# A change to a kernel

A Trainium2 kernel in raw Bass. Each change is traced through the code before it is run; then its result is given, and at the end why.

## The inputs

From the reference program:

~~~python
kernel_name = 'mk_gnn_ffn_d2_gnn_r32_1cc710'
~~~

The reference program's inputs, by name, type and shape:

~~~text
x: float32 [3125, 256]
src: int32 [50000]
dst: int32 [50000]
edge_weight: float32 [50000]
L0_gnn_weight: float32 [256, 256]
L0_gnn_bias: float32 [256]
L0_ffn_W_gat: float32 [256, 16]
L0_ffn_att_src: float32 [4, 4]
L0_ffn_att_dst: float32 [4, 4]
L0_ffn_b_gat: float32 [16]
L0_ffn_ln_gamma: float32 [16]
L0_ffn_ln_beta: float32 [16]
L0_ffn_W1: float32 [4, 256, 512]
L0_ffn_b1: float32 [4, 512]
L0_ffn_W2: float32 [4, 512, 256]
L0_ffn_b2: float32 [4, 256]
L0_ffn_edge_index: int32 [2, 32768]
L1_gnn_W1: float32 [256, 256]
L1_gnn_as1: float32 [4, 64]
L1_gnn_ad1: float32 [4, 64]
L1_gnn_b1: float32 [256]
L1_gnn_W2: float32 [256, 256]
L1_gnn_as2: float32 [4, 64]
L1_gnn_ad2: float32 [4, 64]
L1_gnn_b2: float32 [256]
L1_gnn_WN: float32 [256, 256]
L1_gnn_asN: float32 [4, 64]
L1_gnn_adN: float32 [4, 64]
L1_gnn_bN: float32 [256]
L1_ffn_Wr: float32 [256, 8]
L1_ffn_br: float32 [8]
L1_ffn_W1: float32 [8, 256, 512]
L1_ffn_b1: float32 [8, 512]
L1_ffn_W2: float32 [8, 512, 256]
L1_ffn_b2: float32 [8, 256]
L1_ffn_gamma: float32 [256]
L1_ffn_beta: float32 [256]
~~~

## The kernel

This version passes the check below. Parts that the changes do not touch are left out, as marked.

~~~python
from contextlib import ExitStack
from types import SimpleNamespace
import concourse.bass as bass
from concourse import mybir
P = 128
N = 3125
D = 256
E = 50000
EG = 32768
NT = (N + P - 1) // P
LAST = N - (NT - 1) * P
ET = 4
CH = ET * P
F = 512
COPIES = 8
GN = 5
# ... lines 17 to 30 left out
class Chain:
    def __init__(self, eng, sem):
        self.eng, self.sem, self.n, self.base, self.i, self.per = eng, sem, 0, 0, None, 0
    def enter(self, i, per):
        self.i, self.per, self.base, self.n = i, per, self.base + self.n, 0
    def leave(self, trips):
        assert self.n == self.per, (self.n, self.per)
        self.i, self.base, self.n = None, self.base + self.per * trips, 0
    def next(self, ins):
        ins.then_inc(self.sem, 1)
        self.n += 1
        at = self.base + self.n
        self.eng.wait_ge(self.sem, at if self.i is None else self.i * self.per + at)
def setup(nc, block, m, x_in):
    made, loaded, zeroed, iotas = m.sem("const_made"), m.sem("x_loaded"), m.sem("x_zeroed"), m.sem("iota_made")
    steps = m.sem("setup_steps")
    @block.gpsimd
    def _(pool):
        nc.gpsimd.memset(m.ident[:, :], 0.0).then_inc(made, 1)
        nc.gpsimd.memset(m.before[:, :], 1.0).then_inc(made, 1)
# ... lines 51 to 53 left out
        pool.wait_ge(made, 2)
        nc.gpsimd.affine_select(out=m.ident[:, :], in_=m.ident[:, :], compare_op=ALU.not_equal, fill=1.0, base=0,
                                pattern=[[-1, P]], channel_multiplier=1).then_inc(made, 1)
        nc.gpsimd.affine_select(out=m.before[:, :], in_=m.before[:, :], compare_op=ALU.is_gt, fill=0.0, base=0,
                                pattern=[[1, P]], channel_multiplier=-1).then_inc(made, 1)
        pool.wait_ge(made, 4)
# ... lines 60 to 79 left out
def sort_edges(nc, block, m, name, key_in, val_in, w_in, nch, rec_dram, rec, bucket):
# ... lines 81 to 83 left out
    assert pf * fc == edges and fc % COPIES == 0
    ncol = nch * ET
    dummy = P * ncol
    half = COPIES // 2
    trips = fc // COPIES
    loaded, cleared, rec_filled, passed = (m.sem(f"{name}_{s}") for s in ("loaded", "cleared", "recfilled", "passed"))
    steps, ends, sums, placed, staged, back = (m.sem(f"{name}_{s}") for s in ("steps", "ends", "sums", "placed", "staged", "back"))
    sent = [m.dma_sem(f"{name}_sent{s}") for s in range(2)]
    key, hi, val = m.sort_key[:, 0:fc], m.sort_hi[:, 0:fc], m.sort_val[:, 0:fc]
    w, lo_f, val_f = m.sort_w[:, 0:fc], m.sort_lo_f[:, 0:fc], m.sort_val_f[:, 0:fc]
    lo_i, place, row = m.sort_lo[:, 0:fc], m.sort_place[:, 0:fc], m.sort_row[:, 0:fc]
# ... lines 95 to 98 left out
    total, nchunk, cend, add = small[:, 3, 0:NT], small[:, 4, 0:NT], small[:, 5, 0:NT], small[:, 6, 0:NT]
    total_i = m.sort_small_i[:, :]
    ps_before, ps_total = m.psum[0][:, 0:NT], m.psum[0][:, 64:64 + NT]
    parts = m.work[:, 0:COPIES * 3 * ncol].rearrange("p (k c) -> p k c", k=COPIES)
    @block.sync
    def _(sp):
# ... lines 105 to 107 left out
        if w_in is not None:
            sp.dma_start(w[0:pf, :], w_in.rearrange("(p f) -> p f", f=fc)).then_inc(loaded, 16)
        for k in range(COPIES):
            sp.dma_start(rec_dram[k][0:dummy, :].rearrange("(p c) k -> p (c k)", p=P), m.work[:, 0:3 * ncol]).then_inc(rec_filled, 16)
        for s in range(2):
            sp.wait_ge(sent[s], trips * half * 16)
        for k in range(COPIES):
            sp.dma_start(parts[:, k, :], rec_dram[k][0:dummy, :].rearrange("(p c) k -> p (c k)", p=P)).then_inc(back, 16)
    @block.tensor
    def _(pe):
        pe.wait_ge(ends, 1)
        nc.tensor.matmul(ps_before, m.before[:, :], own, start=True, stop=True)
        nc.tensor.matmul(ps_total, m.ones[:, :], own, start=True, stop=True).then_inc(sums, 1)
    @block.vector
    def _(dve):
        chain = Chain(dve, steps)
        nc.vector.memset(key, NT * P)
        nc.vector.memset(val, 0)
        nc.vector.memset(w, 0.0)
        nc.vector.memset(prev, 0.0)
        nc.vector.memset(m.work[:, 0:3 * ncol], 0.0).then_inc(cleared, 1)
        dve.wait_ge(cleared, 1)
        dve.wait_ge(loaded, 48 if w_in is not None else 32)
        nc.vector.tensor_scalar(lo_i, key, P - 1, None, ALU.bitwise_and)
        chain.next(nc.vector.tensor_scalar(place, key, 7, None, ALU.logical_shift_right))
        chain.next(nc.vector.tensor_copy(hi, place))
        chain.next(nc.vector.tensor_tensor(mask, hi.unsqueeze(1).to_broadcast([P, NT, fc]),
                                           m.iota[:, 0:NT].unsqueeze(2).to_broadcast([P, NT, fc]), ALU.is_equal))
        dve.wait_ge(rec_filled, 16 * COPIES)
        flat = m.work[:, 10000:15000].bitcast(BF16)[:, 0:NT * fc]
        chain.next(nc.vector.tensor_tensor_scan(m.work[:, 0:NT * fc], m.ones[:, 0:1].to_broadcast([P, NT * fc]), flat,
                                                0.0, ALU.mult, ALU.add))
        chain.next(nc.vector.tensor_copy(cum, count[:, :, fc - 1]))
        nc.vector.tensor_copy(prev[:, 1:NT], cum[:, 0:NT - 1]).then_inc(placed, 1)
        dve.wait_ge(placed, 1)
        nc.vector.tensor_tensor(own, cum, prev[:, 0:NT], ALU.subtract).then_inc(ends, 1)
        dve.wait_ge(sums, 1)
        chain.next(nc.vector.tensor_scalar(total, ps_total, float(CH - 1), None, ALU.add))
        chain.next(nc.vector.tensor_copy(total_i, total))
        chain.next(nc.vector.tensor_scalar(total_i, total_i, 9, None, ALU.logical_shift_right))
        chain.next(nc.vector.tensor_copy(nchunk, total_i))
        chain.next(nc.vector.tensor_tensor_scan(cend, m.ones[:, 0:NT], nchunk, 0.0, ALU.mult, ALU.add))
        chain.next(nc.vector.tensor_tensor(add, cend, nchunk, ALU.subtract))
        chain.next(nc.vector.scalar_tensor_tensor(add, add, float(CH), ps_before, ALU.mult, ALU.add))
        chain.next(nc.vector.tensor_tensor(add, add, prev[:, 0:NT], ALU.subtract))
        chain.next(nc.vector.tensor_scalar(add, add, -1.0, None, ALU.add))
        chain.next(nc.vector.tensor_tensor(count, count, add.unsqueeze(2).to_broadcast([P, NT, fc]), ALU.add))
        chain.next(nc.vector.tensor_tensor(count, count, mask, ALU.mult))
        chain.next(nc.vector.tensor_reduce(hi, count.rearrange("p b f -> p f b"), AX.X, ALU.add))
        chain.next(nc.vector.tensor_copy(place, hi))
        nc.vector.tensor_scalar(m.sort_hi2[:, 0:fc], key, float(NT * P), m.dummy[:, 0:1] if nch == NCH else m.dummy[:, 1:2], ALU.is_ge, ALU.mult)
        chain.next(nc.vector.tensor_scalar(row, place, P - 1, None, ALU.bitwise_and))
        chain.next(nc.vector.tensor_scalar(place, place, 7, None, ALU.logical_shift_right))
        chain.next(nc.vector.scalar_tensor_tensor(hi, row, float(ncol), place, ALU.mult, ALU.add))
        chain.next(nc.vector.tensor_tensor(row, hi, m.sort_hi2[:, 0:fc], ALU.add))
        cmp = m.work[:, 0:NT * nch].rearrange("p (c b) -> p c b", b=NT)
        chain.next(nc.vector.tensor_tensor(cmp, cend.unsqueeze(1).to_broadcast([P, nch, NT]),
                                           m.iotac[:, 0:nch].unsqueeze(2).to_broadcast([P, nch, NT]), ALU.is_le))
        chain.next(nc.vector.tensor_reduce(m.sort_hi2[:, 0:nch], cmp, AX.X, ALU.add))
# ... lines 167 to 179 stand in the diff
        chain.next(nc.vector.tensor_copy(m.small[:, 0:1], m.ones[:, 0:1]))
        for k in range(0, COPIES, 4):
            chain.next(nc.vector.tensor_tensor(parts[:, k, :], parts[:, k, :], parts[:, k + 2, :], ALU.add))
        chain.next(nc.vector.tensor_tensor(rec, parts[:, 0, :], parts[:, 4, :], ALU.add))
        low = rec.rearrange("p (c k) -> p c k", k=3)[:, :, 0]
        chain.next(nc.vector.tensor_scalar(low, low, -1.0, None, ALU.add))
    @block.gpsimd
    def _(pool):
        pool.wait_ge(rec_filled, 16 * COPIES)
        with pool.Fori(0, trips) as i:
            for s in range(2):
                pool.wait_ge(staged, i * 2 + s + 1)
                pool.sem_inc(passed, 1)
                for f in range(half):
                    nc.gpsimd.indirect_dma_start(
                        out=rec_dram[s * half + f], out_offset=bass.IndirectOffsetOnAxis(ap=m.stage_row[s][:, f:f + 1], axis=0),
                        in_=m.stage_rec[s][:, f, :], in_offset=None).then_inc(sent[s], 16)
def norm_rows(nc, block, m, name, src, dst, tiles=NT):
    steps, var_ready, std_ready = m.sem(f"{name}_steps"), m.sem(f"{name}_var"), m.sem(f"{name}_std")
    square = m.work[:, 0:tiles * D].rearrange("p (t d) -> p t d", t=tiles)
    mean, var, std = (m.stats[:, k, 0:tiles] for k in range(3))
    def wide(a):
        return a.unsqueeze(2).to_broadcast([P, tiles, D])
    @block.vector
    def _(dve):
        chain = Chain(dve, steps)
        chain.next(nc.vector.tensor_reduce(mean, src, AX.X, ALU.add))
        chain.next(nc.vector.tensor_scalar(mean, mean, 1.0 / D, None, ALU.mult))
        chain.next(nc.vector.tensor_tensor(dst, src, wide(mean), ALU.subtract))
        chain.next(nc.vector.tensor_tensor(square, dst, dst, ALU.mult))
        chain.next(nc.vector.tensor_reduce(var, square, AX.X, ALU.add))
        nc.vector.tensor_scalar(var, var, 1.0 / D, LN_EPS, ALU.mult, ALU.add).then_inc(var_ready, 1)
        dve.wait_ge(std_ready, 1)
        chain.next(nc.vector.reciprocal(std, std))
        chain.next(nc.vector.tensor_tensor(dst, dst, wide(std), ALU.mult))
    @block.scalar
    def _(act):
        act.wait_ge(var_ready, 1)
        nc.scalar.activation(std, var, ACT.Sqrt).then_inc(std_ready, 1)
def project(nc, block, m, name, w_in, width, src, table, att_src=None, att_dst=None, keep_t=None):
    dh = width // HEADS
    rw = width + 2 * HEADS if att_src is not None else width
    staged, turned, turned_sb, done, taken, rows, stored, w_loaded, mult = (
        m.sem(f"{name}_{s}") for s in ("staged", "turned", "turnedsb", "done", "taken", "rows", "stored", "wloaded", "mult"))
    xs, xt = m.slot_x, m.slot_xt
    TB = 3
    ps_t = [m.psum[j % TB][:, 0:2 * P].rearrange("p (k n) -> p k n", k=2) for j in range(GN)]
    ps_h = [m.psum[TB + j][:, 0:width] for j in range(GN)]
    wt = m.w_mat[:, :, 0:width]
    acc = m.acc
    trips = NT // GN
    @block.sync
    def _(sp):
        sp.dma_start(wt, w_in.rearrange("(k p) n -> p k n", p=P)).then_inc(w_loaded, 16)
        if att_src is not None:
            sp.dma_start(m.att[:, 0, 0:width], att_src.rearrange("h c -> (h c)").partition_broadcast(P)).then_inc(w_loaded, 16)
# ... lines 236 to 276 stand in the diff
            chain.enter(i, 0 if att_src is None else 2 * GN)
            for j in range(GN):
                t = i * GN + j
                dve.wait_ge(done, i * GN + j + 1)
                if att_src is None:
                    nc.vector.tensor_scalar(acc[:, t, 0:width], ps_h[j], 0.0, None, ALU.add).then_inc(taken, 1)
                    continue
                heads = acc[:, t, 0:width + HEADS].rearrange("p (h w) -> p h w", h=HEADS)
                prod, sm = m.prod, m.small
                nc.vector.tensor_scalar(heads[:, :, 0:dh], ps_h[j].rearrange("p (h c) -> p h c", h=HEADS), 0.0, None, ALU.add)
# ... lines 287 to 293 stand in the diff
                dve.wait_ge(rows, t + 1)
                chain.next(nc.vector.tensor_tensor(sm[:, 0:HEADS], m.state[:, t, 0:HEADS], acc[:, t, width + HEADS:rw], ALU.add))
                chain.next(nc.vector.scalar_tensor_tensor(m.state[:, t, HEADS:2 * HEADS], sm[:, 0:HEADS], 0.2, sm[:, 0:HEADS],
                                                          ALU.mult, ALU.max))
        chain.leave(trips)
def sum_edges(nc, block, m, name, table, rec, bucket, nch):
    passed, copied, staged, hot, summed, taken, out = (m.sem(f"{name}_{s}") for s in ("passed", "copied", "staged", "hot", "summed", "taken", "out"))
    landed = [m.dma_sem(f"{name}_landed{s}") for s in range(2)]
    rows = [m.rows[s][:, :, 0:D] for s in range(2)]
    ps = [m.psum[s][:, 0:D] for s in range(2)]
    nrec = ET * 3
    @block.vector
    def _(dve):
        def stage(c, s, first):
            nc.vector.tensor_scalar(m.stage[s][:, :, :].rearrange("p t k -> p (t k)"), rec[:, bass.ds(c * nrec, nrec)], 0.0, None, ALU.add).then_inc(copied, 1)
            dve.wait_ge(copied, c + 1)
            nc.vector.tensor_copy(m.stage_idx[s][:, :], m.stage[s][:, :, 1]).then_inc(staged, 1)
            for t in range(ET):
                ins = nc.vector.tensor_scalar(m.hot[s][:, t, :], m.iota[:, :], m.stage[s][:, t, 0:1], m.stage[s][:, t, 2:3],
                                              ALU.is_equal, ALU.mult)
            ins.then_inc(hot, 1)
# ... lines 315 to 322 stand in the diff
            stage(s, s, True)
        with dve.Fori(0, nch // 2 - 1) as i:
            for s in range(2):
                take(i * 2 + s, s)
                stage(i * 2 + (2 + s), s, False)
        for s in range(2):
            take(nch - 2 + s, s)
    @block.gpsimd
    def _(pool):
        with pool.Fori(0, nch // 2) as i:
            for s in range(2):
                pool.wait_ge(staged, i * 2 + s + 1)
                pool.sem_inc(passed, 1)
                for t in range(ET):
                    nc.gpsimd.indirect_dma_start(
                        out=rows[s][:, t, :], out_offset=None, in_=table,
                        in_offset=bass.IndirectOffsetOnAxis(ap=m.stage_idx[s][:, t:t + 1], axis=0)).then_inc(landed[s], 16)
    @block.tensor
    def _(pe):
        with pe.Fori(0, nch // 2) as i:
            for s in range(2):
                pe.wait_ge(hot, i * 2 + s + 1)
                pe.wait_ge(landed[s], i * (16 * ET) + 16 * ET)
                for t in range(ET):
                    ins = nc.tensor.matmul(ps[s], m.hot[s][:, t, :], rows[s][:, t, :], start=t == 0, stop=t == ET - 1)
                ins.then_inc(summed, 1)
def attend_edges(nc, block, m, name, width, table, rec, bucket, nch):
    dh = width // HEADS
    w1 = dh + 1
    hw = HEADS * w1
    rw = hw + HEADS
    nrec = ET * 3
    SL = 3
    s_ = lambda n: m.sem(f"{name}_{n}")
    passed, copied, staged, hot, pen_r, hott, hott_sb, best, best_t, top, spread, score, wexp, shrink, scaled, summed, taken, chain_s = (
        s_(n) for n in ("passed", "copied", "staged", "hot", "pen", "hott", "hottsb", "best", "bestt", "top", "spread", "score", "wexp",
                        "shrink", "scaled", "summed", "taken", "chain"))
    landed = [m.dma_sem(f"{name}_landed{s}") for s in range(SL)]
    rows = [m.rows[s][:, :, 0:rw] for s in range(SL)]
    ps_hott, ps_best, ps_spread = m.psum[0], m.psum[1], m.psum[2]
    ps_sum = [m.psum[3 + s][:, 0:hw] for s in range(2)]
    trips = nch // 6
    @block.gpsimd
    def _(pool):
        with pool.Fori(0, nch // SL) as i:
            for s in range(SL):
                pool.wait_ge(staged, i * SL + s + 1)
                pool.sem_inc(passed, 1)
                for t in range(ET):
                    nc.gpsimd.indirect_dma_start(
                        out=rows[s][:, t, :], out_offset=None, in_=table,
                        in_offset=bass.IndirectOffsetOnAxis(ap=m.stage_idx[s][:, t:t + 1], axis=0)).then_inc(landed[s], 16)
    @block.vector
    def _(dve):
        chain = Chain(dve, chain_s)
        def stage(c, s):
            nc.vector.tensor_scalar(m.stage[s][:, :, :].rearrange("p t k -> p (t k)"), rec[:, bass.ds(c * nrec, nrec)], 0.0, None, ALU.add).then_inc(copied, 1)
            dve.wait_ge(copied, c + 1)
            nc.vector.tensor_copy(m.stage_idx[s][:, :], m.stage[s][:, :, 1]).then_inc(staged, 1)
            nc.vector.tensor_tensor(m.hot[s][:, :, :], m.iota[:, :].unsqueeze(1).to_broadcast([P, ET, P]),
                                    m.stage[s][:, :, 0:1].to_broadcast([P, ET, P]), ALU.is_equal).then_inc(hot, 1)
        def maximum(c, s, i3, z):
# ... lines 385 to 387 left out
            for t in range(ET):
                for h in range(HEADS):
                    a = rows[s][:, t, hw + h:hw + h + 1]
# ... lines 391 to 398 left out
        def load_bucket(c):
            return dve.value_load(bucket[0:1, bass.ds(c, 1)], min_val=0, max_val=NT)
# ... lines 401 to 412 left out
        def scores(c, s, z):
# ... lines 414 to 417 left out
            chain.next(nc.vector.tensor_tensor(v, rows[s][:, :, hw:rw], sp[:, :, 0:4], ALU.add))
# ... lines 419 to 421 left out
        def scale(c, s, z):
            dve.wait_ge(wexp, c + 1)
            nc.vector.tensor_tensor(
                m.msg[z][:, 0:ET * hw].rearrange("p (t h w) -> p t h w", t=ET, h=HEADS),
                rows[s][:, :, 0:hw].rearrange("p t (h w) -> p t h w", h=HEADS),
                m.wexp[z][:, :].rearrange("p (t h) -> p t h", t=ET).unsqueeze(3).to_broadcast([P, ET, HEADS, w1]),
                ALU.mult).then_inc(scaled, 1)
        def take(b, c, z):
# ... lines 430 to 434 left out
            nc.vector.tensor_tensor(acc, acc, ps_sum[z], ALU.add).then_inc(taken, 1)
            dve.wait_ge(taken, c + 1)
        def body(c, k, i3, first=False, last2=False, last=False):
# ... lines 438 to 446 left out
            if not (last or last2):
                stage(c + 2, (s + 2) % 3)
# ... lines 449 to 451 left out
        stage(0, 0)
        stage(1, 1)
# ... lines 454 to 456 left out
        per = 3 + 5 + 3 + 1
        with dve.Fori(0, trips - 2) as i:
            chain.enter(i, 6 * per)
            for k in range(6):
                body(i * 6 + (6 + k), k, i * 2 + (2 + k // 3))
        chain.leave(trips - 2)
# ... lines 463 to 467 left out
    def _(act):
# ... lines 469 to 484 left out
        with act.Fori(0, trips - 2) as i:
# ... lines 486 to 494 left out
    def _(pe):
# ... lines 496 to 513 left out
        def sums(c, s, z):
            pe.wait_ge(scaled, c + 1)
            if not isinstance(c, int) or c >= 2:
                pe.wait_ge(taken, c + (-1))
# ... lines 518 to 533 left out
        with pe.Fori(0, trips - 2) as i:
# ... lines 535 to 576 left out
def gate_nodes(nc, block, m, name, b_in, gamma_in, beta_in):
# ... lines 578 to 580 left out
    at = [0]
    def take(*shape):
# ... lines 583 to 585 left out
        v = m.work[:, at[0]:at[0] + n]
        at[0] += n
# ... lines 588 to 591 left out
    sc = take(NT * NE).rearrange("p (t e) -> p t e", t=NT)
    rank = take(NT * NE).rearrange("p (t e) -> p t e", t=NT)
    gt = take(NT * NE * NE).rearrange("p (t i j) -> p t i j", t=NT, i=NE)
    eq = take(NT * NE * NE).rearrange("p (t i j) -> p t i j", t=NT, i=NE)
    def wide(a, w=W):
        return a.unsqueeze(2).to_broadcast([P, NT, w])
    def par(k):
        return m.bias[:, k * W:(k + 1) * W].unsqueeze(1).to_broadcast([P, NT, W])
    @block.sync
    def _(sp):
        for k, a in enumerate((b_in, gamma_in, beta_in)):
            sp.dma_start(m.bias[:, k * W:(k + 1) * W], a.partition_broadcast(P)).then_inc(loaded, 16)
    @block.vector
    def _(dve):
        chain = Chain(dve, steps)
        attended(nc, m, chain, W, agg)
        dve.wait_ge(loaded, 48)
        chain.next(nc.vector.tensor_tensor(agg, agg, par(0), ALU.add))
        chain.next(nc.vector.tensor_reduce(mean, agg, AX.X, ALU.add))
        chain.next(nc.vector.tensor_scalar(mean, mean, 1.0 / W, None, ALU.mult))
        chain.next(nc.vector.tensor_tensor(agg, agg, wide(mean), ALU.subtract))
        chain.next(nc.vector.tensor_tensor(sq, agg, agg, ALU.mult))
        chain.next(nc.vector.tensor_reduce(var, sq, AX.X, ALU.add))
        nc.vector.tensor_scalar(var, var, 1.0 / W, LN_EPS, ALU.mult, ALU.add).then_inc(var_ready, 1)
        dve.wait_ge(std_ready, 1)
        chain.next(nc.vector.reciprocal(std, std))
        chain.next(nc.vector.tensor_tensor(agg, agg, wide(std), ALU.mult))
        chain.next(nc.vector.tensor_tensor(agg, agg, par(1), ALU.mult))
        chain.next(nc.vector.tensor_tensor(agg, agg, par(2), ALU.add))
        chain.next(nc.vector.tensor_reduce(sc, agg.rearrange("p t (h e) -> p t e h", h=HEADS), AX.X, ALU.add))
        chain.next(nc.vector.tensor_scalar(sc, sc, 1.0 / HEADS, None, ALU.mult))
        rank_of(nc, m, chain, sc, gt, eq, rank, NE, NT)
        chain.next(nc.vector.tensor_reduce(top, sc, AX.X, ALU.max))
        nc.vector.tensor_tensor(sc, sc, wide(top, NE), ALU.subtract).then_inc(to_exp, 1)
        chain.next(nc.vector.tensor_scalar(rank, rank, 2.0, None, ALU.is_lt))
        dve.wait_ge(exped, 1)
        chain.next(nc.vector.tensor_tensor(sc, sc, rank, ALU.mult))
        chain.next(nc.vector.tensor_reduce(tot, sc, AX.X, ALU.add))
        chain.next(nc.vector.reciprocal(tot, tot))
        chain.next(nc.vector.tensor_tensor(m.gates[:, :, :].rearrange("p e t -> p t e"), sc, wide(tot, NE), ALU.mult))
    @block.scalar
    def _(act):
        act.wait_ge(var_ready, 1)
        nc.scalar.activation(std, var, ACT.Sqrt).then_inc(std_ready, 1)
        act.wait_ge(to_exp, 1)
        nc.scalar.activation(sc, sc, ACT.Exp).then_inc(exped, 1)
def rank_of(nc, m, chain, sc, gt, eq, rank, ne, nt):
    at_j = sc.unsqueeze(2).to_broadcast([P, nt, ne, ne])
    at_i = sc.unsqueeze(3).to_broadcast([P, nt, ne, ne])
    chain.next(nc.vector.tensor_tensor(gt, at_j, at_i, ALU.is_gt))
    chain.next(nc.vector.tensor_tensor(eq, at_j, at_i, ALU.is_equal))
    chain.next(nc.vector.tensor_tensor(eq, eq, m.lower[:, 0:ne, 0:ne].unsqueeze(1).to_broadcast([P, nt, ne, ne]), ALU.mult))
    chain.next(nc.vector.tensor_tensor(gt, gt, eq, ALU.add))
    chain.next(nc.vector.tensor_reduce(rank, gt, AX.X, ALU.add))
def turn_rows(nc, block, m, name):
    staged, turned, out = m.sem(f"{name}_staged"), m.sem(f"{name}_turned"), m.sem(f"{name}_out")
# ... lines 648 to 666 stand in the diff
def route(nc, block, m, name, wr_in, br_in, w1_in, b1_in, w2_in, b2_in):
    NE = 8
    capacity = float(-(-int(N * 1.25) // NE))
    assert capacity == 489.0
    loaded, steps, summed, mean_in, logits_in, e1, e1d, e2, e2d, e3, e3d, index, wide_in = (
        m.sem(f"{name}_{s}") for s in ("loaded", "steps", "summed", "mean", "logits", "e1", "e1d", "e2", "e2d", "e3", "e3d",
                                       "index", "wide"))
    got = m.dma_sem(f"{name}_got")
    work = m.work
    colsum = work[:, 12000:12000 + D]
    mu = work[:, 12256:12258]
    muw = work[:, 12300:12300 + 2 * P].rearrange("p (k n) -> p k n", k=2)
    wr = work[:, 12600:12600 + 2 * NE].rearrange("p (k e) -> p k e", k=2)
    br = work[:, 12620:12620 + NE]
    rw, ex, scl = work[:, 12640:12648], work[:, 12650:12658], work[:, 12660:12668]
    top, tot = work[:, 12670:12671], work[:, 12671:12672]
    gt = work[:, 12700:12764].rearrange("p (t i j) -> p t i j", t=1, i=NE)
    eq = work[:, 12764:12828].rearrange("p (t i j) -> p t i j", t=1, i=NE)
    rank = work[:, 12830:12838]
    sel, val, num = work[:, 12840:12848], work[:, 12850:12852], work[:, 12852:12854]
    diff = work[:, 12854:12855]
    ps_mean, ps_logit = m.psum[6][:, 0:2], m.psum[7][:, 0:NE]
    offs = work[:, 12860:12874]
    offs_i = m.expert_rows
    @block.sync
    def _(sp):
        sp.dma_start(wr, wr_in.rearrange("(k p) e -> p k e", p=P)).then_inc(loaded, 16)
        sp.dma_start(br, br_in.partition_broadcast(P)).then_inc(loaded, 16)
    @block.tensor
    def _(pe):
        pe.wait_ge(summed, 1)
        for k in range(2):
            nc.tensor.matmul(ps_mean[:, k:k + 1], colsum[:, k * P:(k + 1) * P], m.ones[:, 0:1], start=True, stop=False)
            ins = nc.tensor.matmul(ps_mean[:, k:k + 1], m.xn[0:LAST, NT - 1, k * P:(k + 1) * P], m.ones[0:LAST, 0:1], start=False, stop=True)
        ins.then_inc(mean_in, 1)
        pe.wait_ge(wide_in, 1)
        pe.wait_ge(loaded, 32)
        for k in range(2):
            ins = nc.tensor.matmul(ps_logit, muw[:, k, :], wr[:, k, :], start=k == 0, stop=k == 1)
        ins.then_inc(logits_in, 1)
    @block.vector
    def _(dve):
        chain = Chain(dve, steps)
        nc.vector.tensor_reduce(colsum, m.xn[:, 0:NT - 1, :].rearrange("p t d -> p d t"), AX.X, ALU.add).then_inc(summed, 1)
        dve.wait_ge(mean_in, 1)
        chain.next(nc.vector.tensor_scalar(mu, ps_mean, 1.0 / N, None, ALU.mult))
        nc.vector.tensor_copy(muw, mu.unsqueeze(2).to_broadcast([P, 2, P])).then_inc(wide_in, 1)
        dve.wait_ge(logits_in, 1)
        chain.next(nc.vector.tensor_tensor(rw, ps_logit, br, ALU.add))
        for n, (ready, done) in enumerate(((e1, e1d), (e2, e2d))):
            chain.next(nc.vector.tensor_reduce(top, rw, AX.X, ALU.max))
            nc.vector.tensor_scalar(rw, rw, top, None, ALU.subtract).then_inc(ready, 1)
            dve.wait_ge(done, 1)
            chain.next(nc.vector.tensor_reduce(tot, ex, AX.X, ALU.add))
            chain.next(nc.vector.reciprocal(tot, tot))
            chain.next(nc.vector.tensor_scalar(rw, ex, tot, None, ALU.mult))
# ... lines 723 to 728 left out
        for k in range(2):
            chain.next(nc.vector.tensor_scalar(sel, rank, float(k), None, ALU.is_equal))
            chain.next(nc.vector.tensor_tensor(ex, sel, rw, ALU.mult))
            chain.next(nc.vector.tensor_reduce(val[:, k:k + 1], ex, AX.X, ALU.add))
            chain.next(nc.vector.tensor_tensor(ex, sel, m.iota[:, 0:NE], ALU.mult))
            chain.next(nc.vector.tensor_reduce(num[:, k:k + 1], ex, AX.X, ALU.add))
        nc.vector.tensor_tensor(diff, val[:, 1:2], val[:, 0:1], ALU.subtract).then_inc(e3, 1)
        dve.wait_ge(e3d, 1)
        chain.next(nc.vector.tensor_scalar(tot, diff, 1.0, None, ALU.add))
        chain.next(nc.vector.reciprocal(tot, tot))
        chain.next(nc.vector.tensor_copy(m.gates[:, 0, :], tot.to_broadcast([P, NT])))
        chain.next(nc.vector.tensor_tensor(tot, tot, diff, ALU.mult))
        chain.next(nc.vector.tensor_copy(m.gates[:, 1, :], tot.to_broadcast([P, NT])))
        for k in range(2):
            for c in range(2):
                chain.next(nc.vector.tensor_scalar(offs[:, 7 * k + c:7 * k + c + 1], num[:, k:k + 1], float(D), float(c * P), ALU.mult, ALU.add))
            for c in range(4):
                chain.next(nc.vector.tensor_scalar(offs[:, 7 * k + 2 + c:7 * k + 3 + c], num[:, k:k + 1], float(F), float(c * P), ALU.mult, ALU.add))
            chain.next(nc.vector.tensor_tensor(offs[:, 7 * k:7 * k + 6], offs[:, 7 * k:7 * k + 6], m.pid[:, 0:1].to_broadcast([P, 6]), ALU.add))
            chain.next(nc.vector.tensor_copy(offs[:, 7 * k + 6:7 * k + 7], num[:, k:k + 1]))
        nc.vector.tensor_copy(offs_i[:, :], offs).then_inc(index, 1)
    @block.scalar
    def _(act):
        for ready, done in ((e1, e1d), (e2, e2d)):
            act.wait_ge(ready, 1)
            nc.scalar.activation(ex, rw, ACT.Exp).then_inc(done, 1)
        act.wait_ge(e3, 1)
        nc.scalar.activation(diff, diff, ACT.Exp).then_inc(e3d, 1)
    @block.gpsimd
    def _(pool):
        def gather(out, table, col):
            nc.gpsimd.indirect_dma_start(out=out, out_offset=None, in_=table,
                                         in_offset=bass.IndirectOffsetOnAxis(ap=offs_i[:, col:col + 1], axis=0)).then_inc(got, 16)
        pool.wait_ge(index, 1)
        for k in range(2):
            for c in range(2):
                gather(m.w1[k][:, c, :], w1_in.rearrange("e d f -> (e d) f"), 7 * k + c)
            for c in range(4):
                gather(m.w2[k][:, c, :], w2_in.rearrange("e f d -> (e f) d"), 7 * k + 2 + c)
                gather(m.b1[k][:, c:c + 1], b1_in.rearrange("e (f o) -> (e f) o", o=1), 7 * k + 2 + c)
            gather(m.b2[k][:, :], b2_in, 7 * k + 6)
        pool.wait_ge(got, 2 * 11 * 16)
def experts(nc, block, m, name, ne, out, params=None):
    loaded = [m.sem(f"{name}_loaded{s}") for s in range(2)]
    hidden, gelud, made, added = (m.sem(f"{name}_{s}") for s in ("hidden", "gelud", "made", "added"))
    half = GN * P // 2
    ps_h = [m.psum_all[:, 2 * b:2 * b + 2, 0:half] for b in range(2)]
    ps_y = [m.psum[4 + j % 4][:, 0:D] for j in range(GN)]
    trips = NT // GN
    KF = F // P
    ht = m.work[:, 0:KF * GN * P].rearrange("p (k n) -> p k n", k=KF)
    @block.sync
    def _(sp):
        if params is not None:
            w1_in, b1_in, w2_in, b2_in = params
# ... lines 784 to 790 stand in the diff
                    sp.dma_start(m.b1[s][:, :], b1_in[e].rearrange("(k p) -> p k", p=P)).then_inc(loaded[s], 16)
# ... lines 792 to 797 stand in the diff
                pe.wait_ge(loaded[s], 64 * (e // 2 + 1))
# ... lines 799 to 839 stand in the diff
    loaded, steps, made, stored = m.sem("fin_loaded"), m.sem("fin_steps"), m.sem("fin_made"), m.sem("fin_stored")
    @block.sync
    def _(sp):
        sp.dma_start(m.bias[:, :], gamma_in.partition_broadcast(P)).then_inc(loaded, 16)
        sp.dma_start(m.prod[:, 0, :], beta_in.partition_broadcast(P)).then_inc(loaded, 16)
        sp.wait_ge(made, 1)
        sp.dma_start(y_out[0:(NT - 1) * P, :].rearrange("(t p) d -> p t d", p=P), m.xn[:, 0:NT - 1, :]).then_inc(stored, 16)
        sp.dma_start(y_out[(NT - 1) * P:N, :], m.xn[0:LAST, NT - 1, :]).then_inc(stored, 16)
        sp.wait_ge(stored, 32)
    @block.vector
    def _(dve):
        chain = Chain(dve, steps)
        dve.wait_ge(loaded, 32)
        chain.next(nc.vector.tensor_tensor(m.x[:, :, :], m.x[:, :, :], m.prod[:, 0, :].unsqueeze(1).to_broadcast([P, NT, D]), ALU.add))
        chain.next(nc.vector.tensor_tensor(m.xn[:, :, :], m.xn[:, :, :], m.bias[:, :].unsqueeze(1).to_broadcast([P, NT, D]), ALU.mult))
        nc.vector.tensor_tensor(m.xn[:, :, :], m.xn[:, :, :], m.x[:, :, :], ALU.add).then_inc(made, 1)
def memory(nc, ctx):
    m = SimpleNamespace(turn=0, semaphores=None)
    def sb(name, shape, dt=F32):
        return ctx.enter_context(nc.sbuf_tensor(name, shape, dt))
    m.dma_sem = lambda name: ctx.enter_context(nc.semaphore(name))
    m.x = sb("x", [P, NT, D])
    m.xn = sb("xn", [P, NT, D])
    m.xt = sb("xt", [P, 2, NT * P])
    m.hidden = m.xt[:, :, :].rearrange("p k n -> p (k n)").rearrange("p (t d) -> p t d", t=NT)
    m.acc = sb("acc", [P, NT + 1, D + 2 * HEADS])
    m.state = sb("state", [P, NT + 1, 2 * HEADS])
    m.den = sb("den", [P, NT, HEADS])
    m.work = sb("work", [P, 15000])
    m.rec = [sb(f"rec{k}", [P, n * ET * 3]) for k, n in enumerate((NCH, NCHG, NCH))]
    m.bucket = [sb(f"bucket{k}", [P, n], I32) for k, n in enumerate((NCH, NCHG, NCH))]
    flat = m.xt[:, :, :].rearrange("p k n -> p (k n)")
    cols = [flat[:, 400 * k:400 * (k + 1)] for k in range(10)]
    m.sort_key, m.sort_val, m.sort_lo, m.sort_place, m.sort_row = (c.bitcast(I32) for c in cols[0:5])
    m.sort_hi, m.sort_w, m.sort_hi2, m.sort_lo_f, m.sort_val_f = cols[5:10]
    m.sort_small = flat[:, 4000:4000 + 8 * 32].rearrange("p (k n) -> p k n", k=8)
    m.sort_small_i = flat[:, 4300:4300 + NT].bitcast(I32)
    m.stage_rec = [sb(f"stage_rec{s}", [P, COPIES // 2, 3]) for s in range(2)]
    m.stage_row = [sb(f"stage_row{s}", [P, COPIES // 2], I32) for s in range(2)]
    m.ident, m.before, m.ones, m.iota = (sb(n, [P, P]) for n in ("ident", "before", "ones", "iota"))
    m.iota_i = m.work[:, 0:P].bitcast(I32)
    m.iota_c = m.work[:, P:P + NCH].bitcast(I32)
    m.pid_i = m.work[:, 300:302].bitcast(I32)
    m.iotac, m.pid, m.dummy, m.lower = sb("iotac", [P, NCH]), sb("pid", [P, 2]), sb("dummy_rows", [P, 2]), sb("lower", [P, 8, 8])
    m.stats = sb("stats", [P, 3, NT])
    m.bias, m.prod, m.att = sb("bias", [P, D]), sb("prod", [P, 2, D]), sb("att", [P, 2, D])
    m.small, m.idle = sb("small", [P, 16]), sb("idle", [P, 1])
    m.gates = sb("gates", [P, 4, NT])
    m.expert_rows = sb("expert_rows", [P, 14], I32)
    m.slot_x = [m.work[:, 256 * j:256 * (j + 1)] for j in range(GN)]
    m.slot_xt = [m.work[:, 1280 + 256 * j:1280 + 256 * (j + 1)].rearrange("p (k n) -> p k n", k=2) for j in range(GN)]
    m.w_mat = m.work[:, 2560:3072].rearrange("p (k n) -> p k n", k=2)
    at = [0]
    def view(*shape):
        n = 1
        for d in shape:
            n *= d
        v = m.work[:, at[0]:at[0] + n]
        at[0] += n
# ... lines 899 to 902 left out
    m.rows = [view(ET, RW) for _ in range(3)]
# ... lines 904 to 908 left out
    m.stage = [view(ET, 3) for _ in range(3)]
# ... lines 910 to 915 left out
    assert at[0] <= 15000
    at[0] = 4 * GN * P
# ... lines 918 to 921 left out
    assert at[0] <= 12000
    m.psum_all = ctx.enter_context(nc.psum_tensor("psum", [P, 8, 512], F32))
    m.psum = [m.psum_all[:, k, :] for k in range(8)]
    return m
SEMAPHORES = 40
class Stage:
    def __init__(self, nc, m):
        self.nc, self.m = nc, m
        if m.semaphores is None:
            m.semaphores = max(nc.free_semaphores) + 1 - 2 * SEMAPHORES
    def __enter__(self):
# ... lines 933 to 936 left out
        m.sem = lambda name: self.ctx.enter_context(nc.semaphore(name, num=next(numbers)))
# ... lines 938 to 947 left out
def program(nc, a, y_out):
    with ExitStack() as ctx:
# ... lines 950 to 953 left out
        sorted_dram = [[nc.dram_tensor(f"sorted{k}_{c}", [P * ET * n + P, 3], F32).ap() for c in range(COPIES)]
                       for k, n in enumerate((NCH, NCHG, NCH))]
# ... lines 956 to 961 left out
        for k, (key, val, w, nch) in enumerate(graphs):
# ... lines 963 to 984 left out
        for k, (w, att_src, att_dst, b) in enumerate(layers):
            with Stage(nc, m) as block:
                project(nc, block, m, f"l{k}p", a["L1_gnn_" + w], D, m.xn if k == 0 else hidden, table_att,
                        a["L1_gnn_" + att_src], a["L1_gnn_" + att_dst])
# ... lines 989 to 1023 left out
~~~

## The check

Each version is built for the chip and then run in the instruction-level simulator with its race detector on. The run must end, and the outputs must be finite and agree with the reference within bounds. A version can fail by a data race, a semaphore race, a deadlock, NaN or inf, wrong values, a read of memory that it has not written, or a refusal by the build. The simulator fills memory that was never written with NaN and refuses most reads of bytes that still belong to an earlier tile.

## Change 1, to the kernel above

~~~diff
--- before.py
+++ after.py
@@ -167,13 +167,16 @@
         chain.next(nc.vector.tensor_copy(bucket[:, 0:nch], m.sort_hi2[:, 0:nch]))
         chain.next(nc.vector.tensor_scalar(lo_f, lo_i, 1.0, None, ALU.add))
         chain.next(nc.vector.tensor_copy(val_f, val))
-        with dve.Fori(0, trips) as i:
+        def stage(at, s):
+            for q, column in enumerate((lo_f, val_f, w)):
+                nc.vector.tensor_scalar(m.stage_rec[s][:, :, q], column[:, bass.ds(at, half)], 0.0, None, ALU.add)
+            nc.vector.tensor_scalar(m.stage_row[s][:, :], row[:, bass.ds(at, half)], 0.0, None, ALU.add).then_inc(staged, 1)
+        for s in range(2):
+            stage(half * s, s)
+        with dve.Fori(1, trips) as i:
             for s in range(2):
                 dve.wait_ge(sent[s], i * (half * 16))
-                at = i * COPIES + half * s
-                for q, column in enumerate((lo_f, val_f, w)):
-                    nc.vector.tensor_scalar(m.stage_rec[s][:, :, q], column[:, bass.ds(at, half)], 0.0, None, ALU.add)
-                nc.vector.tensor_scalar(m.stage_row[s][:, :], row[:, bass.ds(at, half)], 0.0, None, ALU.add).then_inc(staged, 1)
+                stage(i * COPIES + half * s, s)
         dve.wait_ge(back, 16 * COPIES)
         for k in range(0, COPIES, 2):
             nc.vector.tensor_tensor(parts[:, k, :], parts[:, k, :], parts[:, k + 1, :], ALU.add)
@@ -236,41 +239,45 @@
             sp.dma_start(m.att[:, 1, 0:width], att_dst.rearrange("h c -> (h c)").partition_broadcast(P)).then_inc(w_loaded, 16)
         with sp.Fori(0, trips) as i:
             for j in range(GN):
-                sp.wait_ge(taken if att_src is None else rows, i * GN + j + 1)
+                sp.wait_ge(taken if att_src is None else rows, i * GN + j + (2 if att_src is None else 1))
                 sp.dma_start(table[bass.ds(i * (GN * P) + j * P, P), 0:rw], acc[:, i * GN + j, 0:rw]).then_inc(stored, 16)
         sp.wait_ge(stored, 16 * NT)
     @block.scalar
     def _(act):
+        act.sem_inc(turned_sb, 1)
         with act.Fori(0, trips) as i:
             for j in range(GN):
-                act.wait_ge(turned, i * GN)
+                act.wait_ge(turned, i * GN + 1)
                 nc.scalar.copy(xs[j][:, :], src[:, i * GN + j, :]).then_inc(staged, 1)
             for j in range(GN):
-                act.wait_ge(turned, i * GN + j + 1)
-                act.wait_ge(done, i * GN)
+                act.wait_ge(turned, i * GN + j + 2)
+                act.wait_ge(done, i * GN + 1)
                 nc.scalar.copy(xt[j][:, :, :], ps_t[j]).then_inc(turned_sb, 1)
                 if keep_t is not None:
                     nc.scalar.copy(keep_t[:, :, bass.ds(i * (GN * P) + j * P, P)], ps_t[j]).then_inc(turned_sb, 1)
     per = 2 if keep_t is not None else 1
     @block.tensor
     def _(pe):
+        pe.sem_inc(turned, 1)
+        pe.sem_inc(done, 1)
         with pe.Fori(0, trips) as i:
             for j in range(GN):
                 pe.wait_ge(staged, i * GN + j + 1)
-                pe.wait_ge(turned_sb, i * (GN * per) + max(0, j - TB + 1) * per)
+                pe.wait_ge(turned_sb, i * (GN * per) + (max(0, j - TB + 1) * per + 1))
                 for k in range(2):
                     ins = nc.tensor.transpose(ps_t[j][:, k, :], xs[j][:, k * P:(k + 1) * P], m.ident[:, :])
                 ins.then_inc(turned, 1)
             for j in range(GN):
-                pe.wait_ge(turned_sb, i * (GN * per) + (j + 1) * per)
+                pe.wait_ge(turned_sb, i * (GN * per) + ((j + 1) * per + 1))
                 pe.wait_ge(w_loaded, 16 if att_src is None else 48)
-                pe.wait_ge(taken, i * GN)
+                pe.wait_ge(taken, i * GN + 1)
                 for k in range(2):
                     ins = nc.tensor.matmul(ps_h[j], xt[j][:, k, :], wt[:, k, :], start=k == 0, stop=k == 1)
                 ins.then_inc(done, 1)
     @block.vector
     def _(dve):
         chain = Chain(dve, mult)
+        dve.sem_inc(taken, 1)
         if att_src is not None:
             dve.wait_ge(w_loaded, 48)
         with dve.Fori(0, trips) as i:
@@ -287,7 +294,7 @@
                 nc.vector.tensor_scalar(heads[:, :, dh], m.ones[:, 0:HEADS], 1.0, None, ALU.mult)
                 nc.vector.tensor_tensor(prod[:, 1, 0:width], ps_h[j], m.att[:, 1, 0:width], ALU.mult)
                 nc.vector.tensor_tensor(prod[:, 0, 0:width], ps_h[j], m.att[:, 0, 0:width], ALU.mult).then_inc(taken, 1)
-                dve.wait_ge(taken, t + 1)
+                dve.wait_ge(taken, t + 2)
                 nc.vector.tensor_reduce(m.state[:, t, 0:HEADS], prod[:, 1, 0:width].rearrange("p (h c) -> p h c", h=HEADS), AX.X, ALU.add)
                 nc.vector.tensor_reduce(acc[:, t, width + HEADS:rw], prod[:, 0, 0:width].rearrange("p (h c) -> p h c", h=HEADS),
                                         AX.X, ALU.add).then_inc(rows, 1)
@@ -315,8 +322,9 @@
         def take(c, s):
             b = dve.value_load(bucket[0:1, bass.ds(c, 1)], min_val=0, max_val=NT)
             dve.wait_ge(summed, c + 1)
-            dve.wait_ge(taken, c)
+            dve.wait_ge(taken, c + 1)
             nc.vector.tensor_tensor(m.acc[:, b, 0:D], m.acc[:, b, 0:D], ps[s], ALU.add).then_inc(taken, 1)
+        dve.sem_inc(taken, 1)
         nc.vector.memset(m.acc[:, :, :], 0.0).then_inc(out, 1)
         dve.wait_ge(out, 1)
         for s in range(2):
@@ -648,19 +656,21 @@
     ps_t = [m.psum[j][:, 0:2 * P].rearrange("p (k n) -> p k n", k=2) for j in range(GN)]
     @block.scalar
     def _(act):
+        act.sem_inc(out, 1)
         with act.Fori(0, NT // GN) as i:
             for j in range(GN):
-                act.wait_ge(turned, i * GN)
+                act.wait_ge(turned, i * GN + 1)
                 nc.scalar.copy(m.slot_x[j][:, :], m.xn[:, i * GN + j, :]).then_inc(staged, 1)
             for j in range(GN):
-                act.wait_ge(turned, i * GN + j + 1)
+                act.wait_ge(turned, i * GN + j + 2)
                 nc.scalar.copy(m.xt[:, :, bass.ds(i * (GN * P) + j * P, P)], ps_t[j]).then_inc(out, 1)
     @block.tensor
     def _(pe):
+        pe.sem_inc(turned, 1)
         with pe.Fori(0, NT // GN) as i:
             for j in range(GN):
                 pe.wait_ge(staged, i * GN + j + 1)
-                pe.wait_ge(out, i * GN)
+                pe.wait_ge(out, i * GN + 1)
                 for k in range(2):
                     ins = nc.tensor.transpose(ps_t[j][:, k, :], m.slot_x[j][:, k * P:(k + 1) * P], m.ident[:, :])
                 ins.then_inc(turned, 1)
@@ -784,7 +794,7 @@
             for e in range(ne):
                 s = e % 2
                 if e >= 2:
-                    sp.wait_ge(made, NT * (e - 1))
+                    sp.wait_ge(made, NT * (e - 1) + 1)
                 sp.dma_start(m.w1[s][:, :, :], w1_in[e].rearrange("(k p) f -> p k f", p=P)).then_inc(loaded[s], 16)
                 sp.dma_start(m.w2[s][:, :, :], w2_in[e].rearrange("(k p) d -> p k d", p=P)).then_inc(loaded[s], 16)
                 with nc.allow_non_contiguous_dma(reason="512 biases to the partitions of their features"):
@@ -792,6 +802,7 @@
                 sp.dma_start(m.b2[s][0:1, :], b2_in[e:e + 1, :]).then_inc(loaded[s], 16)
     @block.tensor
     def _(pe):
+        pe.sem_inc(made, 1)
         for e in range(ne):
             s = e % 2
             if params is not None:
@@ -799,41 +810,42 @@
             w1, w2, b2 = m.w1[s], m.w2[s], m.b2[s]
             with pe.Fori(0, trips) as i:
                 for f in range(KF):
-                    pe.wait_ge(gelud, i * KF + (e * trips * KF + f))
+                    pe.wait_ge(gelud, i * KF + (e * trips * KF + f + 1))
                     for k in range(2):
                         for hf in range(2):
                             ins = nc.tensor.matmul(ps_h[f % 2][:, hf, :], w1[:, k, f * P:(f + 1) * P],
                                                    m.xt[:, k, bass.ds(i * (GN * P) + hf * half, half)], start=k == 0, stop=k == 1)
                     ins.then_inc(hidden, 1)
-                pe.wait_ge(gelud, i * KF + (e * trips * KF + KF + 1))
-                pe.wait_ge(added, i * GN + e * NT)
+                pe.wait_ge(gelud, i * KF + (e * trips * KF + KF + 2))
+                pe.wait_ge(added, i * GN + (e * NT + 1))
                 for j in range(GN):
                     if j >= 4:
-                        pe.wait_ge(added, i * GN + (e * NT + j - 3))
+                        pe.wait_ge(added, i * GN + (e * NT + j - 2))
                     for k in range(KF):
                         nc.tensor.matmul(ps_y[j], ht[:, k, j * P:(j + 1) * P], w2[:, k, :], start=k == 0, stop=False)
                     nc.tensor.matmul(ps_y[j], m.ones[0:1, :], b2[0:1, :], start=False, stop=True).then_inc(made, 1)
     @block.scalar
     def _(act):
-        act.sem_inc(gelud, 1)
+        act.sem_inc(gelud, 2)
         for e in range(ne):
             if params is not None:
                 act.wait_ge(loaded[e % 2], 64 * (e // 2 + 1))
             with act.Fori(0, trips) as i:
                 for f in range(KF):
                     act.wait_ge(hidden, i * KF + (e * trips * KF + f + 1))
-                    act.wait_ge(made, i * GN + e * NT)
+                    act.wait_ge(made, i * GN + (e * NT + 1))
                     nc.scalar.activation(ht[:, f, :].rearrange("p (a n) -> p a n", a=2), ps_h[f % 2], ACT.Gelu,
                                          bias=m.b1[e % 2][:, f:f + 1]).then_inc(gelud, 1)
     @block.vector
     def _(dve):
+        dve.sem_inc(added, 1)
         for e in range(ne):
             with dve.Fori(0, trips) as i:
                 for j in range(GN):
                     t = i * GN + j
-                    dve.wait_ge(made, i * GN + (e * NT + j + 1))
+                    dve.wait_ge(made, i * GN + (e * NT + j + 2))
                     if e:
-                        dve.wait_ge(added, i * GN + (e * NT + j - NT + 1))
+                        dve.wait_ge(added, i * GN + (e * NT + j - NT + 2))
                     nc.vector.scalar_tensor_tensor(out[:, t, :], ps_y[j], m.gates[:, e, bass.ds(t, 1)], out[:, t, :],
                                                    ALU.mult, ALU.add).then_inc(added, 1)
 def finish(nc, block, m, gamma_in, beta_in, y_out):
~~~

### Trace

1. The diff, hunk by hunk.
 - sort_edges, vector block: staging becomes `stage(at, s)`. Two copies run before a loop that is now `Fori(1, trips)`. It touches `stage_rec`, `stage_row`, `staged` and `sent`.
 - project: `turned_sb`, `turned`, `done` and `taken` each get an initial `sem_inc` of 1. Waits on them in the sync, scalar, tensor and vector blocks are shifted. The PSUM involved is `ps_t` in banks 0-2 and `ps_h` in banks 3-7.
 - project, attention part: `wait_ge(taken, t + 1)` becomes `t + 2`.
 - sum_edges: `taken` starts at 1 and `take` waits for `c + 1`.
 - turn_rows: `out` and `turned` start at 1, with shifted waits.
 - experts: `made` and `added` start at 1 and `gelud` at 2, with shifted waits in all four blocks.

2. sort_edges. The peeled copies are `stage(0, 0)` and `stage(4, 1)`, since half is 4. They leave `staged` at 2. The gpsimd loop, still `Fori(0, trips)`, waits for 1 and 2 on its first trip. The vector loop's i=1 waits for `sent[s]` at 64, which is four scatters of 16 from trip 0, then stages columns 8 and 12. The last trip, i=trips-1, waits for (trips-1)*64. The sync block waits for `trips * half * 16`. The number of staged slots is 2 + 2*(trips-1) = 2*trips, matching the consumer. Could the peeled copies read `lo_f` or `val_f` early? Both are made through `chain.next`, which waits for each. The only wait removed was on `sent >= 0`, which ordered nothing.

3. sort_edges operands. `bass.ds(at, half)` now also takes a plain integer. All four operands stay in SBUF with the same shapes and dtypes, and tensor_scalar on the Vector engine takes them as before.

4. project, `turned`. The tensor block adds 1, then one increment per tile, so after tile t it stands at t+2. The scalar block waits for `i * GN + 1` before refilling `xs`: 1 at i=0 and 6 at i=1, meaning five transposes. It waits for `i * GN + j + 2` before copying `ps_t[j]`: 2 for tile 0 and 3 for tile 1. At i=4, j=4 it wants 26, which is 25 transposes plus 1. Every reader of `turned` is shifted.

5. project, `turned_sb`. It starts at 1. With per=1, the transposes in trip 0 wait for 1, 1, 1, 2, 3, so j=3 reuses bank 0 only after one copy. The matmuls wait for j+2. With per=2 the transposes wait for 1, 1, 1, 3, 5 and the matmuls for 3, 5, 7, 9, 11, which is two copies per tile plus 1. Both agree.

6. project, `taken`. The vector block adds 1 first, so after tile t it is t+2. The matmuls wait for `i * GN + 1`, meaning all earlier trips' tiles. The sync block without attention waits for `i * GN + j + 2`, which is tile t finished. With attention it waits on `rows`, which has no initial increment, and its value j+1 is unchanged. The vector block's own wait is `t + 2`. All are consistent.

7. project, `done`. The tensor block runs `pe.sem_inc(done, 1)`, then `ins.then_inc(done, 1)` per tile, so tile t's matmul takes the count to t+2. The scalar block's `act.wait_ge(done, i * GN + 1)` is shifted. Who else waits on it? The vector loop has `dve.wait_ge(done, i * GN + j + 1)`, directly after `t = i * GN + j`. The third project hunk ends at `with dve.Fori(0, trips) as i:`, the next one starts at the `heads[:, :, dh]` line, and this wait sits between them as unchanged text. Does it still order the read?
 - Trip 0, j=0: it wants 1. The initial increment gives 1 before any matmul.
 - Trip 0, j=1: it wants 2, which is tile 0's matmul only, and then `ps_h[1]` is read.
 - Trip 2, j=2, tile 12: it wants 13, reached after tile 11.
 - Trip 4, j=4, tile 24: it wants 25, reached after tile 23.
 Every read is one matmul group early.

8. Does another wait close this? The attention path has `dve.wait_ge(w_loaded, 48)` before the loop, which orders only the weight and attention-vector DMAs. The matmuls of tile 0 need those same DMAs plus `xt[0]`, so they may start at the same time or later. Inside the tile, the reads of `ps_h[j]` into `heads`, `prod[1]` and `prod[0]` follow the stale wait directly; `taken` and `rows` are waited on only after those reads. Without attention, even `w_loaded` is absent. Any barrier ahead of the block comes before the tensor block's `sem_inc`, so it orders nothing between this matmul and this read.

9. What the read meets. `ps_h[0]` is bank 3. The Vector engine reads it with no order against the two accumulating matmuls writing it. In the Trainium skill's page on PSUM, TensorE writing and VectorE reading one bank × quadrant at once is a collision error, with wrong data for the reader. At j=1 the vector engine may read bank 4 while tile 1's matmuls, issued right behind tile 0's, write it. The value read is old or never-written content, so NaN or wrong numbers are secondary effects. Whether bank 3 was written by an earlier stage depends on lines left out of `program`. The lack of order holds in either case.

10. sum_edges. `taken` begins at 1, and `take(0)` wants 1, `take(1)` wants 2, and the last wants nch, which nch-1 takes plus 1 supply. No printed reader of it remains on the tensor side. The shift closes.

11. turn_rows. `turned` is read at `i * GN + 1` and at `i * GN + j + 2`. `out` is read at `i * GN + 1`: 1 at i=0 and 6 at i=1, after five copies. The initial increments are unconditional and come before any wait in their own blocks, so no cycle forms.

12. experts. `gelud` goes from 1 to 2, with waits f+1 and KF+2; these are the former relations plus 1. `made` is read by sync at `NT * (e - 1) + 1`, by scalar at `e * NT + 1` and by vector at j+2. `added` is read at `e * NT + 1`, j-2 and j-NT+2. At e=1, j=0, i=0 the last gives 25-25+2 = 2, which is expert 0's tile 0 done. All readers are shifted.

13. Weighing. Seven of the eight newly seeded semaphores have all their printed readers moved. `done` in project has one reader left behind, and it guards the only PSUM reads of the projection. The program calls project for every attention layer, so the missing order is met on every schedule. A hang is unlikely, since the stale wait asks for less. The first failure should be the race detector on `ps_h` in banks 3-7; a report of unwritten PSUM or NaN is the alternative way of meeting the same fault.

Verdict before the run: it fails with a data race (chance of passing: 3 in 100).

### Result

The version read memory that it had not written, or went out of bounds.

~~~text
RuntimeError: Attempt to read data for psum tensor psum (id: 1) accessed memory that's uninitialized
~~~

## Trying a fix

Step 7 found this fault. The unwritten `psum` data is `ps_h[j]`, read behind `dve.wait_ge(done, i * GN + j + 1)` in `project`: with `done` seeded to 1, tile 0 passes before any matmul. The wait must ask for j + 2; the other shifted waits agree.

~~~diff
--- before.py
+++ after.py
@@ -285,5 +285,5 @@
             for j in range(GN):
                 t = i * GN + j
-                dve.wait_ge(done, i * GN + j + 1)
+                dve.wait_ge(done, i * GN + j + 2)
                 if att_src is None:
                     nc.vector.tensor_scalar(acc[:, t, 0:width], ps_h[j], 0.0, None, ALU.add).then_inc(taken, 1)
~~~

Tile t brings `done` to t + 2, which is what the vector wait now asks for; the last tile asks for 26, and 25 matmul groups plus the seed supply it. No cycle is added, since tile t's matmul needs only earlier trips' `taken`. The remaining risk is a second fault hidden behind this read, perhaps in the peeled staging or the `experts` counts, though their sums close. A pass is expected. Chance of passing: 93 in 100.

The patched version passed the check.

The run confirms the cause: with that one line changed the version passes, though it was not run on a chip. The patch cures the fault, since each read of `ps_h[j]` again waits for its own tile's matmuls. It asks for no more order than the passing kernel had and gives up no part of the change. The printed code shows no other unshifted wait on a semaphore whose starting count the change raised.

## Why change 1 failed

The deciding rule is the code's own semaphore arithmetic: once a semaphore is seeded with 1, a wait for n counts one completion fewer, which for `done` is one tile. In the passing kernel the same line was right, because `done` started at 0.

A chip would be harmed too: the early read takes old contents, and if it overlaps the matmul, the Trainium skill's page on PSUM gives a collision error with wrong data for the reader.

The trace in hindsight. Steps 7 and 8 found the stale wait and counted it correctly. The error lies in steps 9 and 13, which ranked its effects. Step 9 calls NaN or wrong numbers from never-written content "secondary effects", and step 13 expects "the race detector on `ps_h` in banks 3-7" first. It was assumed, without checking, that the race report comes before the check on written PSUM.

Step 7's own first case pointed the other way: `done` is 1 "before any matmul". The printed `ps_before` and `ps_total` lie in `m.psum[0]`, while `ps_h` starts at `m.psum[TB + j]`, bank 3. So the first read likely meets a bank with no earlier writer, which the simulator refuses by itself; the left-out lines of `program` keep this at likely.

Step 13 also miscounts. Nine semaphores are newly seeded: four in `project`, one in `sum_edges`, two in `turn_rows`, and `made` and `added` in `experts`. Eight had all their printed waits moved, not seven of eight; `gelud` was already seeded and only rose to 2.

Step 13 is also wrong that the stale wait guards "the only PSUM reads of the projection": the scalar block reads `ps_t[j]` from PSUM too, under its own shifted wait on `turned`. Step 7 speaks of a third project hunk, but the diff has two in `project`; the first ends at `with dve.Fori(0, trips) as i:`.

To carry over. When a change alters the starting count of a semaphore, list every wait on it, including those in unchanged lines, and recount each. Where a stale wait lets a read go first, check whether those bytes have any earlier writer before forecasting a race rather than an unwritten read.
